# A change to a kernel

A Trainium2 kernel in Tile. Each change is traced through the code before it is run; then its result is given, and at the end why.

## The inputs

From the reference program:

~~~python
kernel_name = 'mk_conv_preact_d2_conv_nhwc192_2ff76a'
~~~

The reference program's inputs, by name, type and shape:

~~~text
x: float32 [4, 64, 64, 192]
L0_conv_in_proj_weight: float32 [768, 192]
L0_conv_out_proj_weight: float32 [192, 384]
L0_conv_x_proj_weight: float32 [4, 44, 384]
L0_conv_dt_projs_weight: float32 [4, 384, 12]
L0_conv_dt_projs_bias: float32 [4, 384]
L0_conv_A_logs: float32 [1536, 16]
L0_conv_Ds: float32 [1536]
L0_conv_out_norm_weight: float32 [384]
L0_conv_out_norm_bias: float32 [384]
L1_conv_W_in: float32 [192, 768]
L1_conv_conv_w: float32 [384, 1, 3, 3]
L1_conv_conv_b: float32 [384]
L1_conv_W_x: float32 [384, 44]
L1_conv_W_dt: float32 [12, 384]
L1_conv_b_dt: float32 [384]
L1_conv_A_log: float32 [384, 16]
L1_conv_D_param: float32 [384]
L1_conv_W_out: float32 [384, 192]
L1_conv_gamma: float32 [384]
L1_conv_beta: float32 [384]
~~~

## The kernel

This version passes the check below. Parts that the changes do not touch are left out, as marked.

~~~python
import math
from contextlib import ExitStack
import numpy as np
import concourse.bass as bass
import concourse.tile as tile
from concourse import mybir
from concourse._compat import with_exitstack
F32 = mybir.dt.float32
AF = mybir.ActivationFunctionType
ALU = mybir.AluOpType
NB, HW, CH = 4, 64, 192
L = HW * HW
DI, NS, DR, KD = 384, 16, 12, 4
ND = DI // 128
CB, NC2 = 96, 2
LC = 512
NCH = L // LC
NG = 2
NXD = DR + 2 * NS
NX = 64
NJ = LC // 128
SEG = 128
LN_1E12 = math.log(1e12)
GN_EPS = 1e-5
ALL_ZERO = -105.0
def bc(ap, axis, n):
    ap = ap.unsqueeze(axis)
    shape = list(ap.shape)
    shape[axis] = n
    return ap.to_broadcast(shape)
class Layer:
    def __init__(self, tc, ctx, consts, second, w, scratch, alive=None):
# ... lines 33 to 38 left out
        wp = ctx.enter_context(tc.tile_pool(name=f"w{second:d}", bufs=1))
        def load(name, shape):
            t = wp.tile(shape, F32, name=f"{name}_{second:d}")
            nc.sync.dma_start(t, w[name])
            return t
# ... lines 44 to 51 left out
        if alive is not None:
            self.A_max = wp.tile([128, ND], F32, name="A_max")
            nc.vector.tensor_reduce(self.A_max, self.A[:, 0], mybir.AxisListType.X, ALU.max)
        d = load("D", [128, self.n_xp, ND])
        self.dsum = wp.tile([128, ND], F32, name=f"dsum_{second:d}")
# ... lines 57 to 64 left out
        self.ln_eps = wp.tile([128, 1], F32, name=f"ln_eps_{second:d}")
        nc.vector.memset(self.ln_eps, 1e-5 if second else 1e-6)
        self.gn_eps = wp.tile([128, 1], F32, name=f"gn_eps_{second:d}")
        nc.vector.memset(self.gn_eps, GN_EPS)
        self.ln_q = wp.tile([128, 1], F32, name=f"ln_q_{second:d}")
        nc.vector.memset(self.ln_q, LN_1E12)
    def run(self, src, dst):
        tc = self.tc
        with tc.tile_pool(name="u", bufs=1) as pu:
            self.u = pu.tile([128, ND, L], F32, name="u")
            self.project(src)
            with tc.tile_pool(name="y", bufs=1) as py:
                self.y = py.tile([128, ND, L], F32, name="y")
                self.scans()
                self.finish(src, dst)
    def project(self, src):
        nc, tc, second = self.tc.nc, self.tc, self.second
        with ExitStack() as ctx:
            pool = lambda name, bufs, **k: ctx.enter_context(tc.tile_pool(name=name, bufs=bufs, **k))
# ... lines 84 to 86 left out
            w_in = ps.tile([CB, NC2, 2 * DI], F32, name="w_in")
            nc.sync.dma_start(w_in, self.w["w_in"])
            xT = px.tile([CB, NC2, L], F32, name="xT")
            stats = ps.tile([CB, NC2, NCH, nc.vector.BN_STATS_DIM], F32, name="stats")
            for t in range(NCH):
                xl = pl.tile([128, LC // 128, CH], F32, name="xl")
                nc.sync.dma_start(xl, src[t * LC : (t + 1) * LC, :].rearrange("(j p) c -> p j c", p=128))
                for i in range(NC2):
                    tp = pt.tile([CB, LC], F32, name="tp")
# ... lines 96 to 99 left out
            mv = ps.tile([CB, NC2, 2], F32, name="mv")
            for i in range(NC2):
                nc.vector.bn_aggr(mv[:, i, :], stats[:, i].rearrange("p t s -> p (t s)"))
            g1 = pt.tile([CB, 2 * NC2], F32, name="g1", tag="tp")
            nc.tensor.matmul(g1, self.group, mv.rearrange("p i s -> p (i s)"), start=True, stop=True)
            gs = ps.tile([CB, NC2, 2], F32, name="gs")
            nc.vector.tensor_copy(gs.rearrange("p i s -> p (i s)"), g1)
            dm = ps.tile([CB, NC2], F32, name="dm")
            nc.vector.tensor_sub(dm, mv[:, :, 0], gs[:, :, 0])
            nc.vector.tensor_mul(dm, dm, dm)
            g2 = pt.tile([CB, NC2], F32, name="g2", tag="tp")
            nc.tensor.matmul(g2, self.group, dm, start=True, stop=True)
            rs = ps.tile([CB, NC2], F32, name="rs")
# ... lines 113 to 119 left out
            def in_proj(e, t):
                pp = pm.tile([128, LC], F32, name="pp")
                for i in range(NC2):
                    nc.tensor.matmul(
                        pp,
                        w_in[:, i, e * 128 : (e + 1) * 128],
                        xT[:, i, t * LC : (t + 1) * LC],
                        start=(i == 0),
                        stop=(i == NC2 - 1),
                    )
                return pp
            if second:
                pd, pc = pool("dg", 2), pool("pad", 2)
                rows = LC // HW
                for e in range(ND):
                    dg = pd.tile([128, 9, 128], F32, name="dg")
                    for tap in range(9):
                        nc.vector.tensor_scalar_mul(dg[:, tap, :], self.ident, self.cw[:, e, tap : tap + 1])
                    pad = pc.tile([128, HW + 2, HW + 2], F32, name="pad")
# ... lines 139 to 144 left out
                    for t in range(NCH):
                        cp = pm.tile([128, LC], F32, name="pp")
# ... lines 147 to 160 left out
            for t in range(NCH):
                zg = pl.tile([128, ND, LC], F32, name="zg", bufs=2)
# ... lines 163 to 165 left out
    def scans(self):
        nc, tc, second = self.tc.nc, self.tc, self.second
        with ExitStack() as ctx:
            pool = lambda name, bufs, **k: ctx.enter_context(tc.tile_pool(name=name, bufs=bufs, **k))
# ... lines 170 to 173 left out
            def view(t, k, c):
                if k % 2 == 0:
                    return t[..., c * LC : (c + 1) * LC].rearrange("... (a b) -> ... a b", b=HW)
                n = LC // HW
                order = "p d (h w) -> p d w h" if len(t.shape) == 3 else "p (h w) -> p w h"
                v = t.rearrange(order, w=HW)
                return v[:, :, c * n : (c + 1) * n, :] if len(t.shape) == 3 else v[:, c * n : (c + 1) * n, :]
            def fold(ap):
                return ap.rearrange("... (a b) -> ... a b", b=HW)
            def along(ap, k):
                return ap if k < 2 else ap[:, ::-1]
            def last(ap, k):
                return ap[..., LC - 1 : LC] if k < 2 else ap[..., 0:1]
# ... lines 187 to 191 left out
            def prepare(k, c, first):
                ws = 0 if second else k
                xp = ps_x.tile([NXD, LC], F32, name="xp")
                for d in range(ND):
                    nc.tensor.matmul(
                        xp, self.w_xp[:, d, ws, :], view(self.u[:, d, :], k, c), start=(d == 0), stop=(d == ND - 1)
                    )
                xd = pv.tile([NXD, LC], F32, name="xd")
                nc.scalar.copy(xd, xp)
                rows = self.bc_pool.tile([2 * NS, LC], F32, name="rows")
                nc.sync.dma_start(rows, xd[DR:NXD, :])
                dt = pv.tile([128, ND, LC], F32, name="dt")
                e = pv.tile([128, ND, LC], F32, name="dtu")
                w = pv.tile([128, ND, LC], F32, name="cum", bufs=2 if second else 1)
                for d in range(ND):
                    dp = ps_d.tile([128, LC], F32, name="dp")
                    nc.tensor.matmul(
                        dp, self.w_dt[:, ws, d * 128 : (d + 1) * 128], xd[0:DR, :], start=True, stop=True
                    )
                    bias = self.b_dt[:, ws, d : d + 1]
                    nc.scalar.activation(dt[:, d, :], dp, AF.Relu, bias=bias)
                    nc.scalar.activation(e[:, d, :], dp, AF.Abs, bias=bias)
                nc.scalar.activation(e, e, AF.Exp, scale=-1.0)
                nc.scalar.activation(w, e, AF.Identity, bias=self.one)
                nc.vector.scalar_tensor_tensor(e, w, 1.0, e, ALU.subtract, ALU.subtract)
                nc.scalar.activation(w, w, AF.Ln)
                nc.vector.tensor_sub(w, w, e)
                nc.vector.tensor_add(dt, dt, w)
                dtu = e
                for d in range(ND):
                    nc.vector.tensor_mul(fold(dtu[:, d, :]), fold(dt[:, d, :]), view(self.u[:, d, :], k, c))
                if second:
                    cum = w
                    for d in range(ND):
                        nc.vector.tensor_tensor_scan(
                            along(cum[:, d, :], k),
                            self.one.to_broadcast([128, LC]),
                            along(dt[:, d, :], k),
                            0.0 if first else last(cum_before["cum"][:, d, :], k),
                            ALU.mult,
                            ALU.add,
                        )
                    cum_before["cum"] = cum
                    if short:
                        end = pv.tile([128, ND, 1], F32, name="end")
                        nc.vector.tensor_mul(end, last(cum, k), self.A_max.unsqueeze(2))
                        top = pv.tile([128, 1], F32, name="top")
                        nc.vector.tensor_reduce(
                            top, end.rearrange("p d o -> p (d o)"), mybir.AxisListType.X, ALU.max
                        )
                        nc.vector.tensor_max(self.alive, self.alive, top)
                return dt, dtu, w, rows
# ... lines 244 to 249 left out
            for at, (k, c, first) in enumerate(items):
                ws = 0 if second else k
                dt, dtu, cum, rows = ready
                yp = [ps_y.tile([128, LC], F32, name="yp") for _ in range(ND)]
                for g in range(NS // NG):
                    bct = pb.tile([128, NG, 2, LC], F32, name="bct")
# ... lines 256 to 259 left out
                    a = pw.tile([128, NG, ND, LC], F32, name="a")
                    x = pw.tile([128, NG, ND, LC], F32, name="x")
# ... lines 262 to 292 left out
                    carry[g] = pk.tile([128, NG, ND], F32, name=f"carry{g}")
# ... lines 294 to 314 left out
    def finish(self, src, dst):
        nc, tc = self.tc.nc, self.tc
        with ExitStack() as ctx:
            pool = lambda name, bufs, **k: ctx.enter_context(tc.tile_pool(name=name, bufs=bufs, **k))
# ... lines 319 to 322 left out
            w_out = ctx.enter_context(tc.tile_pool(name="fc", bufs=1)).tile([128, ND, CH], F32, name="w_out")
            nc.sync.dma_start(w_out, self.w["w_out"])
            for t in range(NCH):
                pos = lambda a: a[t * LC : (t + 1) * LC, :].rearrange("(j p) c -> p j c", p=128)
                zg = pl.tile([128, ND, LC], F32, name="zg")
                nc.sync.dma_start(zg, self.xg_dram[t])
                xl = pl.tile([128, nj, CH], F32, name="xl")
                nc.sync.dma_start(xl, pos(src))
                yt = self.y[:, :, t * LC : (t + 1) * LC]
                mean = pm.tile([128, LC], F32, name="mean", tag="m")
                for d in range(ND):
                    nc.tensor.matmul(mean, self.onesm, yt[:, d, :], start=(d == 0), stop=(d == ND - 1))
                dif = pw.tile([128, ND, LC], F32, name="dif")
                nc.vector.tensor_sub(dif, yt, bc(mean, 1, ND))
                sq = pw.tile([128, ND, LC], F32, name="sq")
                nc.scalar.activation(sq, dif, AF.Square)
                var = pm.tile([128, LC], F32, name="var", tag="m")
                for d in range(ND):
                    nc.tensor.matmul(var, self.onesm, sq[:, d, :], start=(d == 0), stop=(d == ND - 1))
                rs = pw.tile([128, LC], F32, name="rs")
# ... lines 343 to 350 left out
                ot = pw.tile([128, nj, CH], F32, name="ot")
                for j in range(nj):
                    op = po.tile([128, CH], F32, name="op")
# ... lines 354 to 363 left out
class FirstLayer:
    def __init__(self, tc, ctx, consts, w, gate, dram):
# ... lines 366 to 370 left out
        wp = ctx.enter_context(tc.tile_pool(name="wf", bufs=1))
        def load(name, shape):
            t = wp.tile(shape, F32, name=f"{name}_f")
            nc.sync.dma_start(t, w[name])
            return t
# ... lines 376 to 383 left out
        self.ln_eps = wp.tile([128, 1], F32, name="ln_eps_f")
        nc.vector.memset(self.ln_eps, 1e-6)
        self.gn_eps = wp.tile([128, 1], F32, name="gn_eps_f")
        nc.vector.memset(self.gn_eps, GN_EPS)
        self.dsum = wp.tile([128, DI], F32, name="dsum_f")
        with tc.tile_pool(name="d4", bufs=1) as pd:
            d4 = pd.tile([128, KD, DI], F32, name="d4")
# ... lines 391 to 394 left out
    def run(self, srcs, dsts):
        with self.tc.tile_pool(name="xT", bufs=1) as px:
            self.xT = px.tile([CB, NC2, L], F32, name="xT")
            self.w_in = px.tile([CB, NC2, 2 * DI], F32, name="w_in")
            self.bias = px.tile([128, 2 * ND], F32, name="bias")
            for b in range(len(srcs) + 1):
                self.between([(srcs[b - 1], dsts[b - 1], self.ys[b - 1], self.gate)] if b else [], srcs[b : b + 1], b)
                if b < len(srcs):
                    self.y_dram = self.ys[b]
                    self.scans()
    def between(self, done, todo, b):
        tc = self.tc
        with ExitStack() as ctx:
            pool = lambda name, bufs, **k: ctx.enter_context(tc.tile_pool(name=name, bufs=bufs, **k))
            psum = lambda name, bufs: pool(name, bufs, space=bass.MemoryType.PSUM)
            steps = []
            if done:
                sbuf = pool("fy", 8), pool("fz", 3), pool("fl", 2), pool("fs", 1), pool("fw", 2)
                banks = (2, 2) if todo else (4, 4)
                steps.append(self.finish_steps(done, sbuf, (psum("fm", banks[0]), psum("fo", banks[1])), pool("fc", 1)))
            if todo:
                banks = (2, 2) if done else (3, 4)
                pm, pt = psum("pm", banks[0]), psum("pt", banks[1])
                steps.append(self.project_steps(todo[0], self.ys[b], pool("ld", 2 if done else 3), pool("st", 1), pm, pt))
            while steps:
                for g in list(steps):
                    if next(g, None) is None:
                        steps.remove(g)
    def norm(self, src, pl, ps, pt):
        nc, xT, w_in = self.tc.nc, self.xT, self.w_in
        nc.sync.dma_start(w_in, self.w["w_in"])
        stats = ps.tile([CB, NC2, NCH, nc.vector.BN_STATS_DIM], F32, name="stats")
        for t in range(NCH):
            xl = pl.tile([128, LC // 128, CH], F32, name="xl")
            nc.sync.dma_start(xl, src[t * LC : (t + 1) * LC, :].rearrange("(j p) c -> p j c", p=128))
            for i in range(NC2):
                tp = pt.tile([CB, LC], F32, name="tp")
# ... lines 432 to 435 left out
        mv = ps.tile([CB, NC2, 2], F32, name="mv")
        for i in range(NC2):
            nc.vector.bn_aggr(mv[:, i, :], stats[:, i].rearrange("p t s -> p (t s)"))
        g1 = pt.tile([CB, 2 * NC2], F32, name="g1", tag="tp")
        nc.tensor.matmul(g1, self.group, mv.rearrange("p i s -> p (i s)"), start=True, stop=True)
        gs = ps.tile([CB, NC2, 2], F32, name="gs")
        nc.vector.tensor_copy(gs.rearrange("p i s -> p (i s)"), g1)
        dm = ps.tile([CB, NC2], F32, name="dm")
        nc.vector.tensor_sub(dm, mv[:, :, 0], gs[:, :, 0])
        nc.vector.tensor_mul(dm, dm, dm)
        g2 = pt.tile([CB, NC2], F32, name="g2", tag="tp")
        nc.tensor.matmul(g2, self.group, dm, start=True, stop=True)
        rs = ps.tile([CB, NC2], F32, name="rs")
        nc.vector.tensor_add(rs, gs[:, :, 1], g2)
        nc.scalar.activation(rs, rs, AF.Sqrt, bias=self.gn_eps[:CB])
        nc.vector.reciprocal(rs, rs)
        for i in range(NC2):
            nc.vector.tensor_scalar_mul(w_in[:, i, :], w_in[:, i, :], rs[:, i : i + 1])
        bp = pt.tile([128, 2 * ND], F32, name="bp", tag="tp")
        for e in range(2 * ND):
            for i in range(NC2):
# ... lines 457 to 462 left out
                )
        nc.vector.tensor_scalar_mul(self.bias, bp, -1.0)
    def in_proj(self, pp, e, t):
        for i in range(NC2):
            self.tc.nc.tensor.matmul(
                pp,
                self.w_in[:, i, e * 128 : (e + 1) * 128],
                self.xT[:, i, t * LC : (t + 1) * LC],
                start=(i == 0),
                stop=(i == NC2 - 1),
            )
        return pp
    def project_steps(self, src, y, pl, ps, pm, pt):
# ... lines 476 to 478 left out
        xw = ps.tile([2 * NX, L], F32, name="xw")
        rows = LC // HW
        for t in range(NCH):
            u = pl.tile([128, ND, LC], F32, name="u")
            for e in range(ND):
                pp = self.in_proj(pm.tile([128, LC], F32, name="pp"), e, t)
                nc.scalar.activation(u[:, e, :], pp, AF.Identity, bias=self.bias[:, e : e + 1])
            for j in range(NJ):
                q = pt.tile([128, DI], F32, name="q", tag="tp")
                for e in range(ND):
                    nc.tensor.transpose(q[:, e * 128 : (e + 1) * 128], u[:, e, j * 128 : (j + 1) * 128], self.ident)
                ut = pl.tile([128, DI], F32, name="ut", bufs=3)
                nc.scalar.copy(ut, q)
                du = pl.tile([128, DI], F32, name="du", bufs=3)
# ... lines 493 to 496 left out
            for by_col in range(2):
                xp = pm.tile([2 * NX, LC], F32, name="xp", tag="pp")
# ... lines 499 to 502 left out
                if by_col:
                    to = xw.rearrange("p (w h) -> p h w", h=HW)[:, t * rows : (t + 1) * rows, :]
                    of = xp.rearrange("p (h w) -> p h w", w=HW)
                    nc.vector.tensor_scalar(to, of, self.xbias, None, ALU.add)
                else:
                    xh = pl.tile([2 * NX, LC], F32, name="xh")
                    nc.vector.tensor_scalar(xh, xp, self.xbias, None, ALU.add)
                    nc.sync.dma_start(self.xp_dram[0][:, t * LC : (t + 1) * LC], xh)
            yield True
        for c in range(NCH):
            nc.sync.dma_start(self.xp_dram[1][:, c * LC : (c + 1) * LC], xw[:, c * LC : (c + 1) * LC])
    def scans(self):
        nc, tc = self.tc.nc, self.tc
        with ExitStack() as ctx:
            pool = lambda name, bufs, **k: ctx.enter_context(tc.tile_pool(name=name, bufs=bufs, **k))
# ... lines 518 to 524 left out
            def along(ap, k):
                return ap if k < 2 else ap[:, ::-1]
            def last(ap, k):
                return ap[..., LC - 1 : LC] if k < 2 else ap[..., 0:1]
            def rows(tile_, dram, k, c):
                if k % 2 == 0:
                    return [(tile_, dram[c * LC : (c + 1) * LC, :].rearrange("(j p) e -> p j e", p=128))]
                v = dram.rearrange("(h w) e -> w h e", w=HW)[c * n8 : (c + 1) * n8]
                v = v.rearrange("(j s) h e -> s h j e", s=2)
                return [(tile_[s * HW : (s + 1) * HW], v[s]) for s in range(2)]
            def load(name, dram, k, c):
                t = p1.tile([128, NJ, DI], F32, name=name)
                for to, of in rows(t, dram, k, c):
                    nc.sync.dma_start(to, of)
                return t
            class Item:
                def __init__(self, k, c):
                    self.k, self.c = k, c
                    self.yold = None
                    r0 = k // 2 * NX
                    self.rows = xp_dram[k % 2][r0 : r0 + NX, c * LC : (c + 1) * LC]
                    self.dp = [None] * ND
                    self.first = c == (0 if k < 2 else NCH - 1)
                def load_rows(self):
                    self.xd = p2.tile([NX, LC], F32, name="xd")
                    nc.sync.dma_start(self.xd, self.rows)
                def turn_b(self):
                    self.bp = ps_m.tile([128, NJ, NS], F32, name="bp", tag="m")
                    for j in range(NJ):
                        part = self.xd[32:48, j * 128 : (j + 1) * 128]
                        nc.tensor.transpose(self.bp[:, j, :], part, ident[32:48, 32:48])
                def keep_b(self):
                    self.bT = p3.tile([128, NJ, NS], F32, name="bT")
                    nc.vector.tensor_copy(self.bT, self.bp)
                def dt_rows(self, d):
                    self.dp[d] = ps_m.tile([128, LC], F32, name="dp", tag="m")
                    w = w_dt[:, self.k, d * 128 : (d + 1) * 128]
                    nc.tensor.matmul(self.dp[d], w, self.xd[0 : DR + 1, :], start=True, stop=True)
                def absolute(self, d):
                    if d == 0:
                        self.e = p1.tile([128, ND, LC], F32, name="e")
                    nc.scalar.activation(self.e[:, d, :], self.dp[d], AF.Abs)
                def exp(self):
                    nc.scalar.activation(self.e, self.e, AF.Exp, scale=-1.0)
                def plus(self):
                    self.wl = p1.tile([128, ND, LC], F32, name="wl")
                    nc.gpsimd.tensor_scalar(self.wl, self.e, 1.0, 1.0, ALU.add, ALU.mult)
                def minus(self):
                    self.dt = p2.tile([128, ND, LC], F32, name="dt")
                    nc.gpsimd.tensor_scalar(self.dt, self.wl, -1.0, 1.0, ALU.add, ALU.mult)
                def log(self):
                    nc.scalar.activation(self.wl, self.wl, AF.Ln)
                def rest(self):
                    nc.gpsimd.tensor_tensor(self.e, self.e, self.dt, ALU.subtract)
                def total(self):
                    nc.gpsimd.tensor_tensor(self.e, self.e, self.wl, ALU.add)
                def delta(self, d):
                    nc.vector.scalar_tensor_tensor(
                        self.dt[:, d, :], self.dp[d], 0.0, self.e[:, d, :], ALU.max, ALU.add
                    )
                def load_u(self):
                    self.uT = load("uT", uT_dram, self.k, self.c)
                def turn(self, b):
                    if b == 0:
                        self.tp = [None] * ND
                        self.dtuT = p2.tile([128, NJ * DI], F32, name="dtuT")
                    self.tp[b] = ps_m.tile([128, LC], F32, name="tp", tag="m")
                    for i in range(NJ):
                        j, d = divmod(b * NJ + i, ND)
                        nc.tensor.transpose(
                            self.tp[b][:, i * 128 : (i + 1) * 128], self.dt[:, d, j * 128 : (j + 1) * 128], ident
                        )
                def times_u(self, b):
                    part = slice(b * LC, (b + 1) * LC)
                    nc.vector.tensor_mul(
                        self.dtuT[:, part], self.tp[b], self.uT.rearrange("p j e -> p (j e)")[:, part]
                    )
                def steps(self):
                    s = lambda f, *a: (lambda: f(*a))
                    r = [(3, 12, "pool", self.load_rows), (2, 0, "pe", self.turn_b), (2, 1, "dve", self.keep_b)]
                    for d in range(ND):
                        r += [(2, 7 + d, "pe", s(self.dt_rows, d)), (2, 10 + d, "act", s(self.absolute, d))]
                    r += [(2, 13, "act", self.exp), (2, 14, "pool", self.plus), (2, 14, "pool", self.load_u)]
                    r += [(2, 14, "pool", self.minus), (1, 2, "act", self.log)]
                    r += [(1, 2, "pool", self.rest), (1, 4, "pool", self.total)]
                    for d in range(ND):
                        r += [(1, 5 + d, "pe", s(self.dt_rows, d)), (1, 7 + d, "dve", s(self.delta, d))]
                    for b in range(ND):
                        r += [(1, 10 + b, "pe", s(self.turn, b)), (1, 11 + b, "dve", s(self.times_u, b))]
                    return r
            w_dt, uT_dram, xp_dram = self.w_dt, self.uT_dram, self.xp_dram
            items = []
            for k in (0, 1):
                for i in range(NCH):
                    pair = [Item(k, i), Item(k + 2, NCH - 1 - i)]
                    items += pair if i < NCH // 2 else pair[::-1]
            flat = [(it, n) for it in items for n in range(NS)]
            N = len(flat)
            carry, xTs, xs, as_, hs, cs, both = {}, {}, {}, {}, {}, {}, {}
            def b_product(g):
                it, n = flat[g]
                xTs[g] = p3.tile([128, NJ, DI], F32, name="xT")
                for j in range(NJ):
                    nc.scalar.mul(xTs[g][:, j, :], it.dtuT[:, j * DI : (j + 1) * DI], it.bT[:, j, n : n + 1])
            def c_rows(g):
                it, n = flat[g]
                cs[g] = p3.tile([128, 2, LC], F32, name="bct")
                nc.sync.dma_start(cs[g], it.rows[48 + n : 50 + n, :].partition_broadcast(128))
            def decay(g):
                it, n = flat[g]
                as_[g] = p3.tile([128, ND, LC], F32, name="a")
                for d in range(ND):
                    scale = self.A[:, it.k, d, n : n + 1]
                    nc.scalar.activation(as_[g][:, d, :], it.dt[:, d, :], AF.Exp, scale=scale)
            def turn_x(g, d):
                xs[g, d] = ps_x.tile([128, LC], F32, name="x")
                for j in range(NJ):
                    nc.tensor.transpose(
                        xs[g, d][:, j * 128 : (j + 1) * 128], xTs[g][:, j, d * 128 : (d + 1) * 128], ident
                    )
            def scan(g, d):
                it, n = flat[g]
                if d == 0 and n % 2 == 0:
                    both[g] = p3.tile([128, 2, ND, LC], F32, name="h")
                    hs[g], hs[g + 1] = both[g][:, 0], both[g][:, 1]
                nc.vector.tensor_tensor_scan(
                    along(hs[g][:, d, :], it.k),
                    along(as_[g][:, d, :], it.k),
                    along(xs.pop((g, d)), it.k),
                    0.0 if it.first else carry[it.k, n - n % 2][:, n % 2, d : d + 1],
                    ALU.mult,
                    ALU.add,
                )
                if d == ND - 1 and n % 2:
                    kept = carry[it.k, n - 1] = pk.tile([128, 2, ND], F32, name=f"carry{it.k // 2}_{n}")
                    nc.vector.tensor_reduce(kept, last(both.pop(g - 1), it.k), mybir.AxisListType.X, ALU.max)
            def c_product(g):
                it, n = flat[g]
                nc.gpsimd.tensor_tensor(hs[g], hs[g], bc(cs[g - n % 2][:, n % 2, :], 1, ND), ALU.mult)
            def add_y(g, b):
                it, n = flat[g]
                if n == 0 and b == 0:
                    it.yp = [ps_y.tile([128, LC], F32, name=f"yp{i}") for i in range(ND)]
                for i in range(NJ):
                    j, d = divmod(b * NJ + i, ND)
                    nc.tensor.matmul(
# ... lines 671 to 673 left out
                        start=n == 0 and i == 0,
                        stop=n == NS - 1,
                        is_transpose=True,
                        skip_group_check=True,
                    )
            def end_y(it, b):
                if b == 0:
                    it.yt = p1.tile([128, NJ, DI], F32, name="yt")
                part = slice(b * LC, (b + 1) * LC)
                yt, yo = (t.rearrange("p j e -> p (j e)")[:, part] for t in (it.yt, it.yold))
                nc.vector.tensor_add(yt, it.yp[b], yo)
                if b == ND - 1:
                    for of, to in rows(it.yt, self.y_dram, it.k, it.c):
                        nc.sync.dma_start(to, of)
            zs = {}
            def gate_in(t, e):
                zs[t, e] = self.in_proj(ps_m.tile([128, LC], F32, name="zp", tag="m"), ND + e, t)
            def gate_out(t, e):
                if e == 0:
                    zs[t] = p1.tile([128, ND, LC], F32, name="zg")
                nc.scalar.activation(zs[t][:, e, :], zs.pop((t, e)), AF.Identity, bias=self.bias[:, ND + e : ND + e + 1])
                if e == ND - 1:
                    nc.sync.dma_start(self.gate[t], zs.pop(t))
            with tc.manual_schedule(engines={nc.tensor.engine, nc.scalar.engine, nc.vector.engine, nc.gpsimd.engine}):
                tc.keep_in_program_order(nc.scalar.preload_act_table_set("natural_log_exp_and_others"))
                plan = {}
                for i, it in enumerate(items):
                    for ahead, n, engine, f in it.steps():
                        if i < ahead:
                            f()
                        else:
                            plan.setdefault((i - ahead) * NS + n, []).append((engine, f))
                for t in range(NCH):
                    for e in range(ND):
                        plan.setdefault(t * NS + 13 + e, []).append(("pe", lambda t=t, e=e: gate_in(t, e)))
                        plan.setdefault(t * NS + 15 + e, []).append(("act", lambda t=t, e=e: gate_out(t, e)))
                def prepare(g, engine):
                    for e, f in plan.get(g, []):
                        if e == engine:
                            f()
# ... lines 714 to 719 left out
                LAG = 3
                late = []
                for g in range(N + LAG + 1):
                    i, n = divmod(g, NS)
                    it = items[i] if g < N else None
                    before = items[i - 1] if i > 0 else None
                    prepare(g, "act")
                    if g + 2 < N:
                        if g % 2 == 0:
# ... lines 729 to 732 left out
                    adds = [[] for _ in range(ND)]
                    ready = [x for x in late if x <= g - LAG and (n > LAG or x // NS < i)][:2]
                    for j, (x, b) in enumerate((x, b) for x in ready for b in range(ND)):
                        adds[j // len(ready)].append((add_y, x, b))
                    late = [x for x in late if x not in ready]
                    for d in range(ND):
                        if g < N:
                            scan(g, d)
                        if d == 1:
                            prepare(g, "dve")
                        if before is not None and (n, d) in ((LAG - 1, 2), (LAG, 0), (LAG, 1)):
                            end_y(before, {2: 0, 0: 1, 1: 2}[d])
                        if g + 1 < N:
# ... lines 746 to 748 left out
                    if g < N:
                        prepare(g, "pe")
                        if n % 2:
                            c_product(g - 1)
                            c_product(g)
                        late.append(g)
                        prepare(g, "pool")
                        if n == 8:
                            it.yold = load("yold", self.y_dram, it.k, it.c)
    def finish(self, batches):
        with ExitStack() as ctx:
            pool = lambda name, bufs, **k: ctx.enter_context(self.tc.tile_pool(name=name, bufs=bufs, **k))
            sbuf = pool("fy", 14), pool("fz", 4), pool("fl", 3), pool("fs", 2), pool("fw", 3)
            banks = [pool(name, 4, space=bass.MemoryType.PSUM) for name in ("fm", "fo")]
            for _ in self.finish_steps(batches, sbuf, banks, pool("fc", 1)):
                pass
    def finish_steps(self, batches, sbuf, banks, pc):
        nc = self.tc.nc
        py, pz, pl, ps, pw = sbuf
        pm, po = banks
        w_out = pc.tile([128, ND, CH], F32, name="w_out")
        nc.sync.dma_start(w_out, self.w["w_out"])
        pos = lambda a, t: a[t * LC : (t + 1) * LC, :].rearrange("(j p) c -> p j c", p=128)
        def start(y):
            r = []
            for t in range(NCH):
                yt = py.tile([128, NJ, DI], F32, name="yt")
                nc.sync.dma_start(yt, pos(y, t))
                r.append([yt])
            for lo, hi in ((0, 2), (2, NCH)):
                n = (hi - lo) * NJ
                mv = ps.tile([128, n, 2], F32, name=f"mv{lo}")
                for t in range(lo, hi):
                    st = pw.tile([128, NJ, nc.vector.BN_STATS_DIM], F32, name="st")
# ... lines 783 to 785 left out
                rs = ps.tile([128, n], F32, name=f"rs{lo}")
                nc.scalar.activation(rs, mv[:, :, 1], AF.Sqrt, bias=self.ln_eps)
                nc.vector.reciprocal(rs, rs)
                off = ps.tile([128, n], F32, name=f"off{lo}")
# ... lines 790 to 794 left out
        def load_gate(gate, t):
            zg = pz.tile([128, ND, LC], F32, name="zg")
            nc.sync.dma_start(zg, gate[t])
            nc.scalar.activation(zg, zg, AF.Silu)
            return zg
        def gated(zg, yt, rs, off):
            for j in range(NJ):
                part = yt[:, j, :]
                nc.scalar.activation(part, part, AF.Identity, scale=rs[:, j : j + 1], bias=off[:, j : j + 1])
            v = pw.tile([128, ND, LC], F32, name="v")
            for d in range(ND):
                vp = pm.tile([128, LC], F32, name="vp")
# ... lines 807 to 810 left out
                nc.scalar.activation(
                    v[:, d, :], vp, AF.Identity, bias=self.beta[:, d : d + 1], scale=self.gamma[:, d : d + 1]
                )
            nc.vector.tensor_mul(v, v, zg)
            return v
        def out(src, dst, t, v):
            xl = pl.tile([128, NJ, CH], F32, name="xl")
            nc.sync.dma_start(xl, pos(src, t))
            ot = pw.tile([128, NJ, CH], F32, name="ot")
            for j in range(NJ):
                op = po.tile([128, CH], F32, name="op")
                for d in range(ND):
                    nc.tensor.matmul(
                        op, v[:, d, j * 128 : (j + 1) * 128], w_out[:, d, :], start=(d == 0), stop=(d == ND - 1)
                    )
                nc.vector.tensor_add(ot[:, j, :], op, xl[:, j, :])
            nc.sync.dma_start(pos(dst, t), ot)
# ... lines 828 to 830 left out
        yield True
        v = gated(zgs.pop(0), *ready[0][0])
        for i, (b, t) in enumerate(flat):
            if i + 2 < len(flat):
                b2, t2 = flat[i + 2]
                zgs.append(load_gate(batches[b2][3], t2))
            if t == NCH // 2 and b + 1 < len(batches):
                ready[b + 1] = start(batches[b + 1][2])
            more = None
            if i + 1 < len(flat):
                b1, t1 = flat[i + 1]
                more = gated(zgs.pop(0), *ready[b1][t1])
            out(batches[b][0], batches[b][1], t, v)
            v = more
            yield True
class Chunk:
    def __init__(self, name, width, dram=None, whole=None):
        self.name, self.width, self.whole = name, width, whole
        if dram is not None:
            shapes = {"dt": [128, ND, LC], "cum": [128, ND, LC], "dtuT": [128, NJ, DI], "bT": [128, NJ, NS]}
            shapes["rows"] = [NS, LC]
            self.dram = {n: dram.tile(shape, F32, name=f"{n}_{name}") for n, shape in shapes.items()}
    def shapes(self):
        nb = self.width // 128
        return {"dt": [128, ND, self.width], "cum": [128, ND, self.width], "dtuT": [128, nb, DI], "bT": [128, nb, NS]}
    def pieces(self, name, t):
        if self.whole is None:
            return [(t, self.dram[name])]
        of, n, r = self.whole.dram[name], self.width // KD, []
        if name in ("dt", "cum"):
            to = t.rearrange("p d (h k w) -> p d h k w", h=2, w=n)
            of = of.rearrange("p d (h k w) -> p d h k w", h=2, w=SEG)
            for d in range(ND):
                for h in range(2):
                    r.append((to[:, d, h], of[:, d, h, :, h * (SEG - n) : h * (SEG - n) + n]))
            return r
        for k in range(KD):
            block, at = divmod(k * n, 128)
            lo = 0 if k < 2 else SEG - n
            r.append((t[at : at + n, block, :], of[lo : lo + n, k, :]))
        return r
    def c_pieces(self, lo, hi, t):
        if self.whole is None:
            return [(t, self.dram["rows"][lo, :])]
        n = self.width // KD
        to = t.rearrange("p (h n k w) -> p h n k w", h=2, n=hi - lo, k=2)
        of = self.whole.dram["rows"][lo:hi, :].rearrange("n (h k w) -> h k n w", h=2, w=SEG)
        at = lambda h: slice(h * (SEG - n), h * (SEG - n) + n)
        return [(to[:, h, :, k, :], of[h, k][:, at(h)]) for h in range(2) for k in range(2)]
def halves(t):
    return t.rearrange("... (h w) -> ... h w", h=2)
def scan_add(nc, to, a, b, first, backward):
    along = (lambda v: v[:, ::-1]) if backward else (lambda v: v)
    nc.vector.tensor_tensor_scan(along(to), along(a), along(b), first, ALU.mult, ALU.add)
class SecondLayer(FirstLayer):
    CLASSES = ((0, 1, 2 * SEG), (1, 4, SEG), (4, 8, SEG // 2), (8, 16, SEG // 4))
    def __init__(self, tc, ctx, consts, w, dram, alive):
# ... lines 888 to 890 left out
        wp = ctx.enter_context(tc.tile_pool(name="ws", bufs=1))
        def load(name, shape):
            t = wp.tile(shape, F32, name=f"{name}_s")
            nc.sync.dma_start(t, w[name])
            return t
# ... lines 896 to 904 left out
        self.A_half = wp.tile([128, 1, ND, NS], F32, name="A_half_s")
        nc.vector.tensor_scalar_mul(self.A_half, self.A, 0.5)
        self.A_max = wp.tile([128, len(self.CLASSES), ND], F32, name="A_max_s")
# ... lines 908 to 910 left out
        self.ln_eps = wp.tile([128, 1], F32, name="ln_eps_s")
        nc.vector.memset(self.ln_eps, 1e-5)
        self.gn_eps = wp.tile([128, 1], F32, name="gn_eps_s")
        nc.vector.memset(self.gn_eps, GN_EPS)
        self.ln_q = wp.tile([128, 1], F32, name="ln_q_s")
        nc.vector.memset(self.ln_q, LN_1E12 / 2)
        self.zero = wp.tile([128, LC], F32, name="zero_s")
        nc.vector.memset(self.zero, 0.0)
        self.keep = wp.tile([128, LC], F32, name="keep_s")
        nc.vector.memset(self.keep, 1.0)
        for at in (0, SEG, 3 * SEG - 1, 4 * SEG - 1):
            nc.vector.memset(self.keep[:, at : at + 1], 0.0)
        self.dg = wp.tile([128, ND, 128], F32, name="dg_s")
# ... lines 924 to 927 left out
    def run(self, batches):
        ucs = [self.dram.tile([128, 2, ND, LC], F32, name=f"uc{b}") for b in range(len(batches))]
        self.project([(src, y, gate, uc) for (src, _, y, gate), uc in zip(batches, ucs)])
        chunks = []
        for b in range(len(ucs)):
            main, ext = (Chunk(f"{name}{b}", LC, self.dram) for name in "ME")
            chunks.append([main, ext, Chunk(f"S{b}", LC // 2, whole=main), Chunk(f"Q{b}", LC // 4, whole=main)])
        self.prepare(ucs, chunks)
        self.scans(chunks, [y for _, _, y, _ in batches])
        self.finish(batches)
    def project(self, batches):
        nc, tc = self.tc.nc, self.tc
        with ExitStack() as ctx:
            pool = lambda name, bufs, **k: ctx.enter_context(tc.tile_pool(name=name, bufs=bufs, **k))
# ... lines 942 to 948 left out
            def normed(src):
                self.xT = px.tile([CB, NC2, L], F32, name="xT")
                self.w_in = ps.tile([CB, NC2, 2 * DI], F32, name="w_in")
                self.bias = ps.tile([128, 2 * ND], F32, name="bias")
                self.norm(src, pl, ps, pt)
                return self.xT, self.w_in, self.bias
            ready = normed(batches[0][0])
            for b, (_, y, gate, uc_dram) in enumerate(batches):
                xT, w_in, bias = ready
                uc = pg.tile([128, 2, ND, LC], F32, name="uc")
                def in_proj(e, t):
                    self.xT, self.w_in = xT, w_in
                    return self.in_proj(pm.tile([128, LC], F32, name="pp"), e, t)
                for e in range(ND):
                    pad = pc.tile([128, HW + 2, HW + 2], F32, name="pad")
# ... lines 964 to 974 left out
                    for q in range(2):
                        nh = half * rows
                        acc = pa.tile([128, nh, HW], F32, name="acc")
                        part = lambda tap: pad[:, q * nh + tap // 3 : q * nh + tap // 3 + nh, tap % 3 : tap % 3 + HW]
                        weight = lambda tap: self.cw[:, e, tap : tap + 1]
                        u = pu.tile([128, nh, HW], F32, name="u")
# ... lines 981 to 994 left out
                        for t in range(half):
                            dq = pq.tile([128, NJ, 128], F32, name="dq")
# ... lines 997 to 1001 left out
                            du = pl.tile([128, NJ, 128], F32, name="du")
# ... lines 1003 to 1009 left out
                for t in range(NCH):
                    for e in range(ND):
                        zg = pl.tile([128, LC], F32, name="zg")
                        nc.scalar.activation(zg, in_proj(ND + e, t), AF.Identity, bias=bias[:, ND + e : ND + e + 1])
                        nc.sync.dma_start(gate[t][:, e, :], zg)
    def prepare(self, ucs, batches):
        nc, tc = self.tc.nc, self.tc
        with ExitStack() as ctx:
            pool = lambda name, bufs, **k: ctx.enter_context(tc.tile_pool(name=name, bufs=bufs, **k))
# ... lines 1019 to 1023 left out
            def ends(t, d, k):
                at = k * SEG + (SEG - 1 if k < 2 else 0)
                return t[:, d, at : at + 1]
            def dt_rows(xd, d):
                dp = ps_d.tile([128, LC], F32, name="dp")
                w = self.w_dt[:, 0, d * 128 : (d + 1) * 128]
                nc.tensor.matmul(dp, w, xd[0 : DR + 1, :], start=True, stop=True)
                return dp
            def start(uc_dram, r):
                uc = p3.tile([128, ND, LC], F32, name="uc")
                nc.sync.dma_start(uc, uc_dram[:, r])
                xp = ps_x.tile([NX, LC], F32, name="xp")
                for d in range(ND):
                    nc.tensor.matmul(xp, self.w_xp[:, d, 0, :], uc[:, d, :], start=(d == 0), stop=(d == ND - 1))
                xd = p3.tile([NX, LC], F32, name="xd")
                nc.scalar.activation(xd, xp, AF.Identity, bias=self.xbias)
                e = p3.tile([128, ND, LC], F32, name="e")
# ... lines 1041 to 1043 left out
                wl = p2.tile([128, ND, LC], F32, name="wl")
                dt = p3.tile([128, ND, LC], F32, name="dt")
# ... lines 1046 to 1051 left out
            def sums(dt, before):
                cum = p3.tile([128, ND, LC], F32, name="cum")
                for d in range(ND):
                    for k in range(KD) if before is not None else range(2):
                        w = SEG if before is not None else LC // 2
                        part = slice(k * w, (k + 1) * w)
                        if before is None:
                            scan_add(nc, cum[:, d, part], self.keep[:, part], dt[:, d, part], 0.0, k == 1)
                        else:
                            one = self.one.to_broadcast([128, SEG])
                            scan_add(nc, cum[:, d, part], one, dt[:, d, part], ends(before, d, k), k >= 2)
                return cum
            def test(cum, r):
                for i, (_, _, n) in enumerate(self.CLASSES):
                    if (n > SEG) != r:
                        continue
                    n -= SEG * r
                    end = p2.tile([128, ND, KD], F32, name="end")
                    v = cum.rearrange("p d (k w) -> p d k w", w=SEG)
                    for k, at in ((0, n - 1), (2, SEG - n)):
                        nc.vector.tensor_mul(end[:, :, k : k + 2], v[:, :, k : k + 2, at], bc(self.A_max[:, i], 2, 2))
                    top = p2.tile([128, 1], F32, name="top")
                    nc.vector.tensor_reduce(top, end.rearrange("p d o -> p (d o)"), mybir.AxisListType.X, ALU.max)
                    nc.vector.tensor_max(self.alive, self.alive, top)
            def keep(chunk, xd, dt, cum, e):
                nc.sync.dma_start(chunk.dram["rows"], xd[48:64, :])
                bp = ps_x.tile([128, NJ, NS], F32, name="bp", tag="xp")
                for j in range(NJ):
                    nc.tensor.transpose(bp[:, j, :], xd[32:48, j * 128 : (j + 1) * 128], ident[32:48, 32:48])
                bT = p3.tile([128, NJ, NS], F32, name="bT")
                nc.vector.tensor_scalar_mul(bT, bp, 0.5)
                nc.sync.dma_start(chunk.dram["bT"], bT)
                dtuT = p2.tile([128, NJ, DI], F32, name="dtuT")
                for j in range(NJ):
                    tp = ps_t.tile([128, DI], F32, name="tp")
# ... lines 1087 to 1107 left out
    def scans(self, batches, ys):
        nc, tc = self.tc.nc, self.tc
        with ExitStack() as ctx:
            pool = lambda name, bufs, **k: ctx.enter_context(tc.tile_pool(name=name, bufs=bufs, **k))
# ... lines 1112 to 1116 left out
            LAG = 2
            HALF = LC // 2
# ... lines 1119 to 1123 left out
            N, PER = len(flat), len(flat) // len(batches)
            def load(it):
                for name, shape in it.shapes().items():
                    t = p1.tile(shape, F32, name=f"{name}{it.name[0]}")
                    for to, of in it.pieces(name, t):
                        nc.sync.dma_start(to, of)
                    setattr(it, name, t)
            sg, xTs, xs, as_, hs, cs, ends = {}, {}, {}, {}, {}, {}, {}
            each = lambda states: [(i, n, HALF // len(states)) for i, n in enumerate(states)]
            def by_state(g, of, to, func, scale=1.0, bias=0.0):
# ... lines 1134 to 1146 left out
                A = self.A if scale == 1.0 else self.A_half
# ... lines 1148 to 1156 left out
            def weight(g):
                sg[g] = p4.tile([128, ND, LC], F32, name="sg")
                by_state(g, flat[g][0].cum, sg[g], AF.Tanh, 0.5, self.ln_q)
            def decay(g):
                as_[g] = p4.tile([128, ND, LC], F32, name="a")
                by_state(g, flat[g][0].dt, as_[g], AF.Exp)
            def blocks(g):
                it, states, _ = flat[g]
                if it.width == 128:
                    w = HALF // len(states)
                    return [(lambda t, i=i: halves(t)[:, :, i * w : (i + 1) * w], 0, n) for i, n in enumerate(states)]
                of = lambda b: (b, states[0]) if it.width == LC else (b // 2, states[b % 2])
                return [(lambda t, b=b: t[:, b * 128 : (b + 1) * 128], *of(b)) for b in range(NJ)]
            def b_product(g):
                it = flat[g][0]
                xTs[g] = p3.tile([128, NJ, DI], F32, name="xT")
                for b, (_, j, n) in enumerate(blocks(g)):
                    nc.scalar.mul(xTs[g][:, b, :], it.dtuT[:, j, :], it.bT[:, j, n : n + 1])
            def c_rows(g):
                it, states, _ = flat[g]
                cs[g] = p3.tile([128, LC], F32, name="bct")
                for to, of in it.c_pieces(states[0], states[-1] + 1, cs[g]):
                    nc.sync.dma_start(to, of.partition_broadcast(128))
            def turn_x(g, d):
                xs[g, d] = ps_x.tile([128, LC], F32, name="x")
                for b, (cols, _, _) in enumerate(blocks(g)):
                    nc.tensor.transpose(cols(xs[g, d]), xTs[g][:, b, d * 128 : (d + 1) * 128], ident)
            def scan(g, d):
                it, states, b = flat[g]
                if d == 0:
                    hs[g] = p5.tile([128, ND, LC], F32, name="h")
# ... lines 1188 to 1197 left out
                if it.name[0] == "M" and states == (0,) and d == ND - 1:
                    ends[b] = p2.tile([128, ND, KD], F32, name="end0")
# ... lines 1200 to 1202 left out
            def c_product(g):
                nc.gpsimd.tensor_tensor(hs[g], hs[g], bc(cs[g], 1, ND), ALU.mult)
            yp = []
            def start_y():
                yp[:] = [ps_y.tile([128, LC], F32, name=f"yp{i}") for i in range(ND)]
                for b in range(ND):
                    nc.tensor.matmul(yp[b], ident, self.zero, start=True, stop=False, skip_group_check=True)
# ... lines 1210 to 1226 left out
            def ext_y(g, b):
                it = flat[g][0]
                if b == 0:
                    it.y = p1.tile([128, NJ, DI], F32, name="yte")
                yq = ps_m.tile([128, LC], F32, name="yq")
                for q in range(b * NJ, (b + 1) * NJ):
                    k, d = divmod(q, ND)
                    nc.tensor.transpose(yq[:, q % NJ * 128 : (q % NJ + 1) * 128], hs[g][:, d, k * SEG : (k + 1) * SEG], ident)
                nc.scalar.copy(it.y.rearrange("p j e -> p (j e)")[:, b * LC : (b + 1) * LC], yq)
                if b == ND - 1:
                    stores.extend(store(it.y, flat[g][2], SEG))
            def end_y(b):
                y = p1.tile([128, NJ, DI], F32, name="ytm")
                for i in range(ND):
                    to = y.rearrange("p j e -> p (j e)")[:, i * LC : (i + 1) * LC]
                    (nc.scalar.copy if i == 1 else nc.vector.tensor_copy)(to, yp[i])
                stores.extend(store(y, b, 0))
            stores = []
            def store(y, b, near):
                far = near + SEG
                v = ys[b].rearrange("(h w) e -> w h e", w=HW)
                r = []
                for k, lo in enumerate((near, near, L - far, L - far)):
                    if k % 2 == 0:
                        r.append((ys[b][lo : lo + SEG, :], y[:, k, :]))
                    else:
                        r += [(v[lo // HW + s], y[s * HW : (s + 1) * HW, k, :]) for s in range(2)]
                return r
            def store_next():
                to, of = stores.pop(0)
                nc.gpsimd.dma_start(to, of, accum_op=ALU.add)
# ... lines 1258 to 1305 left out
def two_layer_vmamba(ctx: ExitStack, tc, x, out, ident, group, w0, w1):
    nc = tc.nc
    cp = ctx.enter_context(tc.tile_pool(name="const", bufs=1))
    dr = ctx.enter_context(tc.tile_pool(name="dram", bufs=1, space=bass.MemoryType.DRAM))
    bc_pool = ctx.enter_context(tc.tile_pool(name="rows", bufs=4, space=bass.MemoryType.DRAM))
    ident_t = cp.tile([128, 128], F32, name="ident")
    nc.sync.dma_start(ident_t, ident)
    group_t = cp.tile([CB, CB], F32, name="group")
    nc.sync.dma_start(group_t, group)
    onesm = cp.tile([128, 128], F32, name="onesm")
    nc.vector.memset(onesm, 1.0 / DI)
    one = cp.tile([128, 1], F32, name="one")
    nc.vector.memset(one, 1.0)
    mid = [dr.tile([L, CH], F32, name=f"mid{b}") for b in range(NB)]
    gate = dr.tile([NCH, 128, ND, LC], F32, name="gate")
    consts = (ident_t, group_t, onesm, one)
    ys = [dr.tile([L, DI], F32, name=f"y{b}") for b in range(NB)]
    with ExitStack() as c0:
        uT = dr.tile([L, DI], F32, name="uT")
        xp = [dr.tile([2 * NX, L], F32, name=f"xp{i}") for i in range(2)]
        layer = FirstLayer(tc, c0, (ident_t, group_t, one), w0, gate, (uT, ys, xp))
        layer.run([x[b] for b in range(NB)], mid)
    alive = cp.tile([128, 1], F32, name="alive")
    nc.vector.memset(alive, -3.0e38)
    with ExitStack() as c1:
        gates = [gate] + [dr.tile([NCH, 128, ND, LC], F32, name=f"gate{b}") for b in range(1, NB)]
        layer = SecondLayer(tc, c1, (ident_t, group_t, one), w1, dr, alive)
        layer.run([(mid[b], out[b], ys[b], gates[b]) for b in range(NB)])
    flag = cp.tile([1, 1], mybir.dt.int32, name="flag")
    with tc.tile_pool(name="alive", bufs=1, space=bass.MemoryType.PSUM) as pa:
        row = pa.tile([1, 128], F32, name="row")
        nc.tensor.transpose(row, alive, ident_t)
        top = cp.tile([1, 1], F32, name="top_all")
# ... lines 1339 to 1401 left out
def kernel(**inputs):
# ... lines 1403 to 1406 left out
    aps = {
        n[3:]: nc.dram_tensor(n, v.shape, mybir.dt.from_np(v.dtype), kind="ExternalInput").ap()
        for n, v in arrays.items()
    }
    out = nc.dram_tensor("out_0", (NB, L, CH), F32, kind="ExternalOutput").ap()
# ... lines 1412 to 1417 left out
~~~

## The check

Each version is built for the chip and then run in the instruction-level simulator with its race detector on. The run must end, and the outputs must be finite and agree with the reference within bounds. A version can fail by a data race, a semaphore race, a deadlock, NaN or inf, wrong values, a read of memory that it has not written, or a refusal by the build. The simulator fills memory that was never written with NaN and refuses most reads of bytes that still belong to an earlier tile. Tile gives a tile its slot at its first write; tiles of one tag take their slots in the order in which the code first writes them, while other ready work may be reordered; a deadlock over slots is found when the kernel is built.

## Change 1, to the kernel above

~~~diff
--- before.py
+++ after.py
@@ -563,7 +563,7 @@
                 def absolute(self, d):
                     if d == 0:
                         self.e = p1.tile([128, ND, LC], F32, name="e")
-                    nc.scalar.activation(self.e[:, d, :], self.dp[d], AF.Abs)
+                    nc.vector.tensor_scalar(self.e[:, d, :], self.dp[d], 0.0, None, ALU.abs_max)
                 def exp(self):
                     nc.scalar.activation(self.e, self.e, AF.Exp, scale=-1.0)
                 def plus(self):
@@ -603,7 +603,7 @@
                     s = lambda f, *a: (lambda: f(*a))
                     r = [(3, 12, "pool", self.load_rows), (2, 0, "pe", self.turn_b), (2, 1, "dve", self.keep_b)]
                     for d in range(ND):
-                        r += [(2, 7 + d, "pe", s(self.dt_rows, d)), (2, 10 + d, "act", s(self.absolute, d))]
+                        r += [(2, 7 + d, "pe", s(self.dt_rows, d)), (2, 8 + d, "dve", s(self.absolute, d))]
                     r += [(2, 13, "act", self.exp), (2, 14, "pool", self.plus), (2, 14, "pool", self.load_u)]
                     r += [(2, 14, "pool", self.minus), (1, 2, "act", self.log)]
                     r += [(1, 2, "pool", self.rest), (1, 4, "pool", self.total)]
~~~

### Trace

1. Hunks.
 - Hunk 1: `absolute` now uses `nc.vector.tensor_scalar(..., 0.0, None, ALU.abs_max)`. It reads PSUM `dp[d]` (pool `ps_m`, tag "m") and writes SBUF `e[:, d, :]` (pool `p1`, tag "e").
 - Hunk 2: its plan entry moves from `(2, 10 + d, "act")` to `(2, 8 + d, "dve")`. Shapes and buffers stay; the queue and the step change.

2. Is the new instruction legal, and is its value right? It has one fp32 tensor input in PSUM, `[128, 512]`, which is one bank, and an fp32 output in SBUF. The Trainium skill's PSUM page lets VectorE read PSUM and limits it to one tensor input from there; this has one. The form `tensor_scalar(to, of, scalar, None, ALU.add)` is already in `project_steps`. The larger of |x| and |0| is |x|, so `exp` with `scale=-1.0` still gets the absolute value. No fault in the arithmetic.

3. Is `dp[d]` written before the new read? `dt_rows(d)` is planned at n = 7, 8, 9 on "pe", which is emitted at the end of an iteration by `prepare(g, "pe")`. `absolute(d)` is at n = 8, 9, 10, emitted by `prepare(g, "dve")` after the scan with d == 1 in the following iteration. So d = 0 goes from end of 7 to middle of 8, d = 1 from 8 to 9, d = 2 from 9 to 10. `exp` at 13 comes after all three. Producer precedes consumer in the code, and Tile supplies the wait across engines. The reads of "m" come earlier than before, so those banks are released sooner.

4. What else lives in tag "e" when `absolute(0)` takes its slot? Each item makes one `e` tile at d == 0. Its last reader is `delta(2)`: `self.dt[:, d, :], self.dp[d], 0.0, self.e[:, d, :]`, planned at `(1, 7 + d, "dve")`. In window w (16 steps), item w+1 runs its deltas at n = 7, 8, 9, while item w+2 runs `absolute` at n = 8, 9, 10. Before the change the first write of the new `e` was at n = 10, one step after the last delta at n = 9. Now it is at n = 8, before that delta. The lifetimes newly overlap.

5. First trips by hand. Items 0 and 1 run their ahead-2 steps at once, since `if i < ahead: f()`. Item 0 also runs its deltas at once, so e(0) is finished before e(1) is written. In window 0, item 1 is in its ahead-1 steps and item 2 in its ahead-2 steps:
 - g = 7: DVE delta(0) of item 1.
 - g = 8: the plan loop visits item 1 before item 2, so DVE runs delta(1) of item 1, then absolute(0) of item 2, the first write of e(2).
 - g = 9: DVE delta(2) of item 1, then absolute(1) of item 2.
 A middle window repeats this. In window 30, item 31's deltas meet no item 32, as there are 32 items. Window 29 is the last with the overlap.

6. Does `p1` have a second slot for "e"? The pool lines (518 to 524) are left out, so the count has to be inferred. The printed fragments place every `p1` reuse just behind a last use: `load_u` at 14 follows `times_u` at 11 to 13, `plus` at 14 follows `total` at 4, and `absolute` at 10 followed `delta` at 9. The name suggests one buffer as well. Space points the same way. Tags e, wl, uT, yold, yt and zg are 6 KiB each, so one set is 36 KiB. `xT` and `w_in` of `run` hold 38 KiB. If `p3` has three buffers (pairs of `h` live over LAG 3 need about that), h, a, xT and bct take 84 KiB. `p2` with two takes about 28 KiB for dt, dtuT and xd. That is 186 KiB before the constants; a second `p1` set would give 222, above the roughly 208 KiB that the SBUF page calls usable. One slot is the strong reading.

7. With one slot, can DVE get past absolute(0) of item 2? It must wait for the release of e(1), which depends on all of e(1)'s accessors, including delta(2) of item 1. That instruction is later on the same DVE queue. The code sits under `tc.manual_schedule(engines={... nc.vector.engine ...})`, so DVE order is the written order and delta(2) cannot be lifted ahead. Writing only column block d = 0 does not help, since the slot belongs to the whole tile. The wait closes on itself: absolute(0) waits for delta(2), which waits behind absolute(0).

8. Remaining place: on the old engine, ACT loses three instructions, and `exp` now takes its input from DVE, a dependency that Tile tracks. Nothing further arises there.

9. Weighing: legality, values and PSUM ordering hold up. The slot cycle on tag "e" would be met at the first window on every schedule, provided `p1` has one buffer, the only unprinted fact involved. The forecast is a deadlock over slots found when the kernel is built.

Verdict before the run: it deadlocks (chance of passing: 7 in 100).

### Result

The version deadlocked.

~~~text
DeadlockException: Deadlock detected!
Tile yold_2100 (needed by I-2101, InstDMACopy from kernel.py::538) is waiting for a slot of tag 'yold' (without tag= or offset=, a tile's tag is its name) of pool 'b1' (bufs=1); all of that tag's slots are held by yold_1339.
Tile uT_1631 (needed by I-1632, InstDMACopy from kernel.py::538) is waiting for a slot of tag 'uT' (without tag= or offset=, a tile's tag is its name) of pool 'b1' (bufs=1); all of that tag's slots are held by uT_929.
Tile xd_2295 (needed by I-2296, InstDMACopy from kernel.py::550) is waiting for a slot of tag 'xd' (without tag= or offset=, a tile's tag is its name) of pool 'b2' (bufs=2); all of that tag's slots are held by xd_1534, xd_933.
Tile e_1316 (needed by I-1317, InstTensorScalarPtr from kernel.py::566) is waiting for a slot of tag 'e' (without tag= or offset=, a tile's tag is its name) of pool 'b1' (bufs=1); all of that tag's slots are held by e_918.
Tile bct_1486 (needed by I-1487, InstDMACopy from kernel.py::632) is waiting for a slot of tag 'bct' (without tag= or offset=, a tile's tag is its name) of pool 'b3' (bufs=3); all of that tag's slots are held by bct_1200, bct_1292, bct_1388.
Tile x_1328 (needed by I-1329, InstMatmult from kernel.py::642) is waiting for a slot of tag 'x' (without tag= or offset=, a tile's tag is its name) of pool 'psx' (bufs=3); all of that tag's slots are held by x_1277, x_1305, x_1318.
Tile xT_1390 (needed by I-1391, InstActivation from kernel.py::628) is waiting for a slot of tag 'xT' (without tag= or offset=, a tile's tag is its name) of pool 'b3' (bufs=3); all of that tag's slots are held by xT_1244, xT_1294, xT_1341.
If the tiles on a line above must be live at the same time, raise bufs= for their tag or give some of them another tag.
  line 1413, in kernel: with tile.TileContext(nc) as tc:
~~~

## Trying a fix

Step 7 found this cycle. The message's `e` line supplies its numbers: `e_1316`, needed by I-1317 at line 566, waits in pool 'b1' (bufs=1) for `e_918`. The entry `(2, 8 + d, "dve")` set it off; a repair must put `absolute(0)` behind `delta(2)` on DVE and free the "m" banks in time.

~~~diff
--- before.py
+++ after.py
@@ -604,5 +604,5 @@
                     r = [(3, 12, "pool", self.load_rows), (2, 0, "pe", self.turn_b), (2, 1, "dve", self.keep_b)]
                     for d in range(ND):
-                        r += [(2, 7 + d, "pe", s(self.dt_rows, d)), (2, 8 + d, "dve", s(self.absolute, d))]
+                        r += [(2, 7 + d, "pe", s(self.dt_rows, d)), (2, 9 + d, "dve", s(self.absolute, d))]
                     r += [(2, 13, "act", self.exp), (2, 14, "pool", self.plus), (2, 14, "pool", self.load_u)]
                     r += [(2, 14, "pool", self.minus), (1, 2, "act", self.log)]
~~~

At n = 9 the earlier item's `delta(2)` is planned first, so it precedes `absolute(0)`. The risk is tag "m", likely two banks: at 10 + d, `times_u(0)` would precede the `absolute(1)` that frees the bank for `turn(0)`. At 9 + d that bank is freed at n = 10, before the product at 11, and `absolute(2)` at 11 still precedes `exp` at 13. A small risk remains in left-out lines or in the first execution of `abs_max`. Chance of passing: 92 in 100.

The patched version was refused by the build.

~~~text
DOES NOT COMPILE: (TensorScalarPtr: I-862)Source Kernel "kernel:"File "kernel.py",line 566 [INTERNAL_ERROR] [NCC_IXCG864] ISA check failed
 6# 0x00005619CCCDA59B in bin/walrus_driver
[cut]
~~~

### A second try, on top of the first

The first try's cause held as far as the run shows: the slot deadlock is no longer reported, and a fault that it hid now shows. I-862, a TensorScalarPtr at line 566, fails code generation's ISA check, NCC_IXCG864; the message is cut and names no field. Line 566 is the `tensor_scalar` line in `absolute`, added by change 1. `project_steps` passes with `None` and `ALU.add`, and `norm` passes with a PSUM input and the immediate -1.0, so `ALU.abs_max` in this instruction is the likely fault. One repair is to form |x| on VectorE from printed forms. Since |x| is the larger of -x and x, a multiply into `e` and a maximum with `dp` supply it. One `scalar_tensor_tensor` over `dp` twice would take two tensor inputs from PSUM, and the Trainium skill's PSUM page says that the second then reads as zeros.

~~~diff
--- before.py
+++ after.py
@@ -564,5 +564,6 @@
                     if d == 0:
                         self.e = p1.tile([128, ND, LC], F32, name="e")
-                    nc.vector.tensor_scalar(self.e[:, d, :], self.dp[d], 0.0, None, ALU.abs_max)
+                    nc.vector.tensor_scalar_mul(self.e[:, d, :], self.dp[d], -1.0)
+                    nc.vector.tensor_max(self.e[:, d, :], self.e[:, d, :], self.dp[d])
                 def exp(self):
                     nc.scalar.activation(self.e, self.e, AF.Exp, scale=-1.0)
~~~

Negation and maximum are exact, and each instruction has one PSUM input. The maximum overwrites its own input elementwise, and Tile orders it behind the multiply. Both stand at the same place in the DVE order, so the slot argument is unchanged: `e` and the "m" bank need nothing emitted later. `exp` now depends on the maximum. What remains is a left-out line or a build rule on `tensor_max` with one PSUM input. Chance of passing: 93 in 100.

The patched version passed the check.

The run confirms that writing `absolute` at `9 + d` as a multiply and a maximum passes; nothing ran on a chip. It cures both faults and keeps the work on VectorE, giving up one step of earliness and the single instruction. "must put `absolute(0)` behind `delta(2)` on DVE" is too strong: a second `e` slot, if it fits, or another queue could also break the cycle. The two "m" banks are inferred from left-out lines; neither `10 + d` nor another `abs_max` form was run.

## Why change 1 failed

Two rules decide the case. By Tile's release rule, a slot frees only after all accessors of its tile; the manual schedule keeps DVE in written order, so a first write cannot wait for a reader behind it there. Before the change, the first write of `e` at n = 10 followed the last delta at n = 9 and sat on ACT.

The second rule is the build's: an instruction that may read PSUM can still fail the ISA check for its operation or its form. `AF.Abs` on ACT had avoided that check on `abs_max`. Replacing the instruction by `tensor_scalar_mul` and `tensor_max` removed the refusal; whether the opcode alone or its combination with `None` and 0.0 caused it was not separated.

On a chip. The build stops while the instructions are being ordered, so no program exists and nothing reaches a chip.

The trace in hindsight. The forecast of a slot deadlock was right; steps 5 and 7 decided it. It missed the second fault: step 9's "legality, values and PSUM ordering hold up" is false for legality, because the build refused the instruction that step 2 had examined. The values of `abs_max` itself were never run.

Step 6 is false in "place every `p1` reuse just behind a last use": `plus` at 14 comes ten steps after `total` at 4, and `yold`, loaded at n == 8, comes five after its last read at n == 3. Its sums recount: 36 + 38 + 84 + 28 = 186 KiB, and 222 with a second set. They rested on left-out pool lines and guessed counts; the message settles one buffer for 'b1', two for 'b2' and three for 'b3'.

Steps 4, 5 and 7 recount correctly, including 32 items and window 29 as the last.

To carry over. When a change moves a tile's first write to another engine or an earlier step under a manual schedule, list the last use of the tile whose slot it needs, which with one buffer is the previous tile of the tag. A first write placed ahead of that use on the same in-order queue closes a cycle, and so does one on another in-order queue if that use waits for something behind the write. Check separately that the new engine's instruction accepts the operation in that exact form; a fault found earlier in the build can hide a refusal.
